# First pass: the projection product moves from the Vector engine to GpSimd, with a whole-bank PSUM copy on the Scalar engine

A Trainium2 kernel in raw Bass, reviewed for correctness before it was run.

## The reference

~~~python
import numpy as np
import jax
import jax.numpy as jnp
def _softmax(x, axis=-1):
    return jax.nn.softmax(x, axis=axis)
def _gelu(x):
    return jax.nn.gelu(x, approximate=True)
def _silu(x):
    return jax.nn.silu(x)
def _sigmoid(x):
    return jax.nn.sigmoid(x)
def _layernorm(x, axis=-1, eps=1e-5):
    m = jnp.mean(x, axis=axis, keepdims=True)
    v = jnp.var(x, axis=axis, keepdims=True)
    return (x - m) / jnp.sqrt(v + eps)
def _scatter_add(tgt, idx, src, axis=0):
    return tgt.at[idx].add(src)
def _segment_sum(src, seg, n):
    return jax.ops.segment_sum(src, seg, n)
kernel_name = 'mk_metaformer_d1_conv_nhwc128_5be36a'
def setup_inputs(seed: int = 0):
    np.random.seed(seed)
    _w = jnp.asarray
    def _rec_inputs():
        import jax
        import jax.numpy as jnp
        _gk = jax.random.key(seed)
        x = -0.000125 + 0.9999 * jax.random.normal(jax.random.fold_in(_gk, 1), (1, 512, 512, 128), jnp.float32)
        return x
    x = _rec_inputs()
    def _L0_conv_setup():
        import jax, jax.numpy as jnp
        import numpy as np
        EPS = 1e-05
        def _ln(x, g, b):
            m = jnp.mean(x, axis=-1, keepdims=True)
            v = jnp.var(x, axis=-1, keepdims=True)
            return (x - m) / jnp.sqrt(v + EPS) * g + b
        key = jax.random.key(seed)
        ks = jax.random.split(key, 16)
        B, N, CZ, C = (1, 512, 128, 16)
        s_cz = 1.0 / np.sqrt(CZ)
        s_c = 1.0 / np.sqrt(C)
        def lin(k, fan_in, shape):
            return jax.random.uniform(k, shape, jnp.float32, -1.0, 1.0) / np.sqrt(fan_in)
        return {'x': jax.random.normal(ks[0], (B, N, N, CZ), jnp.float32), 'Wa1': lin(ks[1], CZ, (CZ, C)), 'ba1': lin(ks[2], CZ, (C,)), 'Wa2': lin(ks[3], CZ, (CZ, C)), 'ba2': lin(ks[4], CZ, (C,)), 'Wb1': lin(ks[5], CZ, (CZ, C)), 'bb1': lin(ks[6], CZ, (C,)), 'Wb2': lin(ks[7], CZ, (CZ, C)), 'bb2': lin(ks[8], CZ, (C,)), 'ln2_g': jnp.ones((C,), jnp.float32), 'ln2_b': jnp.zeros((C,), jnp.float32), 'Wg': lin(ks[9], CZ, (CZ, CZ)), 'bg': lin(ks[10], CZ, (CZ,)), 'Wz': lin(ks[11], C, (C, CZ)), 'bz': lin(ks[12], C, (CZ,))}
    _L0_conv_all = _L0_conv_setup()
    _L0_conv_in = {k: v for k, v in _L0_conv_all.items() if k in ('Wa1', 'ba1', 'Wa2', 'ba2', 'Wb1', 'bb1', 'Wb2', 'bb2', 'ln2_g', 'ln2_b', 'Wg', 'bg', 'Wz', 'bz', )}
    del _L0_conv_all
    def _L0_ffn_setup():
        import jax, jax.numpy as jnp
        import numpy as np
        B, S, D, E, H, O, K = (512, 2048, 128, 64, 512, 128, 8)
        key = jax.random.key(seed)
        k0, k1, k2, k3 = jax.random.split(key, 4)
        x = jax.random.normal(k0, (B, S, D), dtype=jnp.float32)
        gate_w = jax.random.normal(k1, (E, D), dtype=jnp.float32) * (1.0 / np.sqrt(D))
        gate_b = jnp.zeros((E,), dtype=jnp.float32)
        weight1 = jax.random.uniform(k2, (E, D + 1, H), dtype=jnp.float32, minval=-1.0, maxval=1.0) * (1.0 / np.sqrt(D + 1))
        weight2 = jax.random.uniform(k3, (E, H + 1, O), dtype=jnp.float32, minval=-1.0, maxval=1.0) * (1.0 / np.sqrt(H + 1))
        return {'x': x, 'gate_w': gate_w, 'gate_b': gate_b, 'weight1': weight1, 'weight2': weight2}
    _L0_ffn_all = _L0_ffn_setup()
    _L0_ffn_in = {k: v for k, v in _L0_ffn_all.items() if k in ('gate_w', 'gate_b', 'weight1', 'weight2', )}
    del _L0_ffn_all
    return {
        "x": x,
        "L0_conv_Wa1": _L0_conv_in["Wa1"],
        "L0_conv_ba1": _L0_conv_in["ba1"],
        "L0_conv_Wa2": _L0_conv_in["Wa2"],
        "L0_conv_ba2": _L0_conv_in["ba2"],
        "L0_conv_Wb1": _L0_conv_in["Wb1"],
        "L0_conv_bb1": _L0_conv_in["bb1"],
        "L0_conv_Wb2": _L0_conv_in["Wb2"],
        "L0_conv_bb2": _L0_conv_in["bb2"],
        "L0_conv_ln2_g": _L0_conv_in["ln2_g"],
        "L0_conv_ln2_b": _L0_conv_in["ln2_b"],
        "L0_conv_Wg": _L0_conv_in["Wg"],
        "L0_conv_bg": _L0_conv_in["bg"],
        "L0_conv_Wz": _L0_conv_in["Wz"],
        "L0_conv_bz": _L0_conv_in["bz"],
        "L0_ffn_gate_w": _L0_ffn_in["gate_w"],
        "L0_ffn_gate_b": _L0_ffn_in["gate_b"],
        "L0_ffn_weight1": _L0_ffn_in["weight1"],
        "L0_ffn_weight2": _L0_ffn_in["weight2"],
    }
def reference(x, L0_conv_Wa1, L0_conv_ba1, L0_conv_Wa2, L0_conv_ba2, L0_conv_Wb1, L0_conv_bb1, L0_conv_Wb2, L0_conv_bb2, L0_conv_ln2_g, L0_conv_ln2_b, L0_conv_Wg, L0_conv_bg, L0_conv_Wz, L0_conv_bz, L0_ffn_gate_w, L0_ffn_gate_b, L0_ffn_weight1, L0_ffn_weight2):
    import jax
    import jax.numpy as jnp
    def _L0_conv_ref(x, Wa1, ba1, Wa2, ba2, Wb1, bb1, Wb2, bb2, ln2_g, ln2_b, Wg, bg, Wz, bz):
        import jax, jax.numpy as jnp
        import numpy as np
        EPS = 1e-05
        def _ln(x, g, b):
            m = jnp.mean(x, axis=-1, keepdims=True)
            v = jnp.var(x, axis=-1, keepdims=True)
            return (x - m) / jnp.sqrt(v + EPS) * g + b
        direction = 'outgoing'
        a = jax.nn.sigmoid((x @ Wa1 + ba1) * (x @ Wa2 + ba2))
        b = jax.nn.sigmoid((x @ Wb1 + bb1) * (x @ Wb2 + bb2))
        if direction == 'incoming':
            a = jnp.swapaxes(a, 1, 2)
            b = jnp.swapaxes(b, 1, 2)
        g = jax.nn.sigmoid(x @ Wg + bg)
        z = jnp.einsum('bikc,bkjc->bijc', a, b)
        return g * (_ln(z, ln2_g, ln2_b) @ Wz + bz)
    def _L0_ffn_ref(x, gate_w, gate_b, weight1, weight2):
        import jax, jax.numpy as jnp
        import numpy as np
        B, S, D, E, H, O, K = (512, 2048, 128, 64, 512, 128, 8)
        Bn, Sn, Dn = x.shape
        logits = jnp.einsum('bsd,ed->bse', x, gate_w) + gate_b
        probs = jax.nn.softmax(logits, axis=1)
        vals, idx = jax.lax.top_k(probs.transpose(0, 2, 1), K)
        topv = vals.transpose(0, 2, 1)
        topi = idx.transpose(0, 2, 1)
        flat_idx = topi.reshape(Bn, K * E)
        gathered = jnp.take_along_axis(x, flat_idx[:, :, None], axis=1)
        gathered = gathered.reshape(Bn, K, E, Dn)
        pooled = jnp.einsum('bked,bke->bed', gathered, topv)
        ones = jnp.ones((E, Bn, 1), dtype=x.dtype)
        h = jnp.concatenate([pooled.transpose(1, 0, 2), ones], axis=-1)
        h = jax.nn.gelu(jnp.einsum('ebd,edh->ebh', h, weight1), approximate=False)
        h = jnp.concatenate([h, ones], axis=-1)
        out = jnp.einsum('ebh,eho->ebo', h, weight2)
        out = out.transpose(1, 0, 2)
        weighted = jnp.einsum('beo,bke->bkeo', out, topv).reshape(Bn, K * E, O)
        outputs = jnp.zeros((Bn, Sn, O), dtype=x.dtype)
        outputs = outputs.at[jnp.arange(Bn)[:, None], flat_idx].add(weighted)
        return outputs
    def _gn(v, G=32, eps=1e-5):
        B_, H_, W_, C_ = v.shape
        g = v.reshape(B_, H_, W_, G, C_ // G)
        m = jnp.mean(g, axis=(1, 2, 4), keepdims=True)
        s = jnp.var(g, axis=(1, 2, 4), keepdims=True)
        return ((g - m) / jnp.sqrt(s + eps)).reshape(v.shape)
    def _ln_c(v, eps=1e-6):
        m = jnp.mean(v, axis=-1, keepdims=True)
        s = jnp.var(v, axis=-1, keepdims=True)
        return (v - m) / jnp.sqrt(s + eps)
    def _ln_t(v, eps=1e-5):
        m = jnp.mean(v, axis=-1, keepdims=True)
        s = jnp.var(v, axis=-1, keepdims=True)
        return (v - m) / jnp.sqrt(s + eps)
    def _to_tokens(v):
        B_, H_, W_, C_ = v.shape
        return v.reshape(B_, H_ * W_, C_)
    def _from_tokens(t, like):
        return t.reshape(like.shape)
    x = x + _L0_conv_ref(_ln_c(x), L0_conv_Wa1, L0_conv_ba1, L0_conv_Wa2, L0_conv_ba2, L0_conv_Wb1, L0_conv_bb1, L0_conv_Wb2, L0_conv_bb2, L0_conv_ln2_g, L0_conv_ln2_b, L0_conv_Wg, L0_conv_bg, L0_conv_Wz, L0_conv_bz)
    t = _to_tokens(x)
    t = t + _L0_ffn_ref(_ln_t(t), L0_ffn_gate_w, L0_ffn_gate_b, L0_ffn_weight1, L0_ffn_weight2)
    x = _from_tokens(t, x)
    return x
_drawn_inputs = setup_inputs
def setup_inputs(seed=0):
    import zlib
    import numpy as np
    out = dict(_drawn_inputs(seed))
    spreads = {'L0_conv_ln2_g': (1.0, 0.2), 'L0_conv_ln2_b': (0.0, 0.326), 'L0_ffn_gate_b': (0.0, 0.1)}
    factors = {'L0_conv_ba2': 3.431,
     'L0_conv_bb2': 3.527,
     'L0_conv_bg': 8.0,
     'L0_ffn_gate_w': 8.0,
     'L0_ffn_weight1': 8.0,
     'L0_ffn_weight2': 8.0}
    for name, (base, spread) in spreads.items():
        noise = np.random.default_rng([zlib.crc32(name.encode()), seed]).standard_normal(out[name].shape)
        drawn = base * np.exp(spread * noise) if base else spread * noise
        out[name] = jnp.asarray(drawn.astype(out[name].dtype))
    for name, factor in factors.items():
        out[name] = (out[name] * factor).astype(out[name].dtype)
    return out
~~~

## The kernel before

This version passed the check below.

Parts that the change does not touch are left out, as marked.

~~~python
import math
from contextlib import ExitStack
import concourse.bass as bass
from concourse import mybir
F32 = mybir.dt.float32
I32 = mybir.dt.int32
U32 = mybir.dt.uint32
ALU = mybir.AluOpType
ACT = mybir.ActivationFunctionType
AX = mybir.AxisListType
P = 128
CZ = 128
C = 16
E = 64
HID = 512
K = 8
EPS_C = 1e-6
EPS_T = 1e-5
RSQRT_MAGIC = 0x5F3759DF
ROOT_CZ = math.sqrt(CZ)
GT = 8
GU = 8
BATCH = 4
BT = BATCH * GT
QT = 4
QU = 8
RT = QU * QT
QB2 = 4
SLAB = 256
def since(eng, sem, value):
    if not (isinstance(value, int) and value <= 0):
        eng.wait_ge(sem, value)
def build(nc, x, Wa1, ba1, Wa2, ba2, Wb1, bb1, Wb2, bb2, ln2_g, ln2_b, Wg, bg, Wz, bz,
          gate_w, gate_b, weight1, weight2, out):
    N = x.shape[1]
    LN = N.bit_length() - 1
    NBLK = N // P
    GB = N // GT
    NG = NBLK * GB
    LGB = GB.bit_length() - 1
    NQ = NG * GT // QT
    QB = N // QT
    LQB = QB.bit_length() - 1
    NSLAB = NBLK * (N // SLAB)
    SB = N // SLAB
    LSB = SB.bit_length() - 1
    QS = SLAB // QT
    RS = QS // QU
    NROUND = NQ // QU
    NBATCH = NG // BATCH
    NW = 4 * C + CZ + E
    EG = 8
    EC = E // EG
    NCH = NG
# ... lines 55 to 58 left out
    a_dram = nc.dram_tensor("a_dram", (NBATCH, P, C, BT), F32, kind="Internal").ap()
    a_slab = a_dram.rearrange("(b t) p c s -> b p t c s", b=NBLK)
    norm_dram = nc.dram_tensor("norm_dram", (NBATCH, P, 2, BT), F32, kind="Internal").ap()
    norm_slab = norm_dram.rearrange("(h t) p k s -> h p t k s", h=NSLAB)
    cand_dram = nc.dram_tensor("cand_dram", (P, NCH, K + 1), F32, kind="Internal").ap()
    place_dram = nc.dram_tensor("place_dram", (P, NCH, K), U32, kind="Internal").ap()
    place_cells = place_dram.rearrange("p n k -> (p n k)").unsqueeze(1)
    ctx = ExitStack()
    with ctx:
        def sb(name, shape, dt=F32):
            return ctx.enter_context(nc.sbuf_tensor(name, shape, dt))
        def sem(name):
            return ctx.enter_context(nc.semaphore(name))
        b_flat = sb("b_flat", [P, max(NBLK * C * N, E * HID)])
        b_all = b_flat[:, 0:NBLK * C * N].rearrange("p (b c j) -> p b c j", b=NBLK, c=C)
        ident = sb("ident", [P, P])
        w_proj = sb("w_proj", [P, 4 * C])
        w_gate = sb("w_gate", [P, CZ])
        w_exp = sb("w_exp", [P, E])
        w_z = sb("w_z", [P, GT, CZ])
        ARENA = 19016
        arena = sb("arena", [P, ARENA])
        top = [0]
        def carve(*shape):
            n = math.prod(shape)
            v = arena[:, top[0]:top[0] + n]
            top[0] += n
            assert top[0] <= ARENA, top[0]
            names = [f"d{i}" for i in range(len(shape))]
            return v.rearrange(f"p ({' '.join(names)}) -> p {' '.join(names)}",
                               **{m: s for m, s in zip(names[1:], shape[1:])})
        x_in = carve(GU, GT, CZ)
        xT1 = carve(2, GT * P)
        half1 = carve(4, GT, 2 * C)
        prod1 = carve(4, GT, 2 * C)
        a_out = carve(2, C, BT)
        norm1 = carve(2, 4, BT)
        stdT = carve(2, BATCH, P)
        bias1 = carve(GT, 4 * C)
        st1 = carve(BT, 6)
        tmp1 = carve(6, BT)
        w_raw = carve(NW)
        bg_row = carve(CZ)
        bias_rep = carve(4 * C)
        ones_row = carve(P)
        neg_mean = carve(P)
        gw_raw = carve(CZ)
        wz_raw = carve(CZ)
        wz_bias = carve(CZ)
        wz_fold = carve(CZ)
        bz_row = carve(CZ)
        ln2_col = carve(2)
# ... lines 111 to 188 left out
        psum = ctx.enter_context(nc.psum_tensor("psum", [P, 8, 512], F32))
        weights_in = sem("weights_in")
        filled = sem("filled")
        setup_pe = sem("setup_pe")
        setup_dve = sem("setup_dve")
        weights_ready = sem("weights_ready")
        pool_gate = sem("pool_gate")
        act_gate = sem("act_gate")
        dve_gate = sem("dve_gate")
        sp_gate = sem("sp_gate")
        x_loaded = [sem(f"x_loaded{i}") for i in range(GU)]
        bn_done = sem("bn_done")
        dev_ready = sem("dev_ready")
        norm_ready = sem("norm_ready")
        xt_psum = sem("xt_psum")
        xt_ready = sem("xt_ready")
        std_psum = sem("std_psum")
        std_ready = sem("std_ready")
        proj_ready = sem("proj_ready")
        half_ready = sem("half_ready")
        prod_ready = sem("prod_ready")
        scaled = sem("scaled")
        ab_ready = sem("ab_ready")
        a_stored = [sem(f"a_stored{i}") for i in range(2)]
        norm_stored = [sem(f"norm_stored{i}") for i in range(2)]
        xq_loaded = [sem(f"xq_loaded{i}") for i in range(QU)]
        y_stored = [sem(f"y_stored{i}") for i in range(QU)]
        a_loaded = [sem(f"a_loaded{i}") for i in range(2)]
        norm_loaded = sem("norm_loaded")
        norm_copied = sem("norm_copied")
        at_psum = sem("at_psum")
        at_ready = sem("at_ready")
        z_psum = sem("z_psum")
        z_ready = sem("z_ready")
        z_squared = sem("z_squared")
        z_summed = sem("z_summed")
        zn_ready = sem("zn_ready")
        znt_psum = sem("znt_psum")
# ... lines 227 to 278 left out
        block = ctx.enter_context(nc.Block())
        def runs(edge, u, lag):
            return edge is None or (u >= lag if edge == "first" else u < lag)
        def rounds(eng, n, body):
            body(0, "first")
            with eng.Fori(1, n) as r:
                body(r, None)
            body(n, "last")
        def slabs(eng, fill, body, last_body=None, first_body=None):
            def slab(h, start, body):
                at = h * RS
                if start == 0 and first_body:
                    first_body(at, h, 0, None)
                    start = 1
# ... lines 293 to 316 left out
        WEIGHT_DMAS = 5 + 4 + 1 + 2 + 1 + 1 + 3 * GT
        @block.sync
        def _(sp):
            for g in range(GU):
                sp.dma_start(x_in[:, g], x_groups[0, g]).then_inc(x_loaded[g], 16)
            for i, w in enumerate((Wa1, Wb1, Wa2, Wb2)):
                sp.dma_start(w_raw[:, i * C:(i + 1) * C], w).then_inc(weights_in, 16)
# ... lines 324 to 331 left out
            sp.dma_start(bz_row[0:1, :], bz.unsqueeze(0)).then_inc(weights_in, 16)
            with sp.Fori(1, NG // GU) as r:
                for u in range(GU):
                    n = r * GU + u
                    sp.wait_ge(xt_psum, n - GU + 1)
                    sp.wait_ge(bn_done, n - GU + 1)
                    sp.sem_inc(sp_gate, 1)
                    sp.dma_start(x_in[:, u], x_groups[group_at(n)]).then_inc(x_loaded[u], 16)
                    if u % BATCH == BATCH - 1:
                        par = u // BATCH
                        sp.wait_ge(norm_ready, r * 2 - 1 + par)
                        sp.sem_inc(sp_gate, 1)
                        sp.dma_start(norm_dram[r * 2 - 2 + par], norm1[:, par, 0:2]).then_inc(norm_stored[par], 16)
            for par in range(2):
                sp.wait_ge(norm_ready, NBATCH - 1 + par)
                sp.dma_start(norm_dram[NBATCH - 2 + par], norm1[:, par, 0:2]).then_inc(norm_stored[par], 16)
            sp.wait_ge(ab_ready, NG)
            for par in range(2):
                sp.wait_ge(norm_stored[par], NBATCH // 2 * 16)
                sp.wait_ge(a_stored[par], NBATCH // 2 * 16)
            load_a(sp, 0, 0)
            load_a(sp, 0, 1)
            def fill(h):
                since(sp, norm_copied, h * RS)
                sp.sem_inc(sp_gate, 1)
                sp.dma_start(norm_s, norm_slab[h]).then_inc(norm_loaded, 16)
            def body(r, h, rr, edge):
                for u in range(QU):
                    m = r * QU + u
                    if runs(edge, u, 7):
                        q, v = m - 7, (u - 7) % QU
                        sp.wait_ge(y_ready, q + 1)
                        sp.sem_inc(sp_gate, 1)
                        sp.dma_start(out_quads[quad_at(q)], xq[:, v]).then_inc(y_stored[v], 16)
                    if edge == "last":
                        continue
                    if edge is None:
                        sp.wait_ge(y_psum, m - QU + 1)
                        sp.wait_ge(ybn_done, m - QU + 1)
                        sp.sem_inc(sp_gate, 1)
                        sp.wait_ge(y_stored[u], r * 16)
                        sp.sem_inc(sp_gate, 1)
                    sp.dma_start(xq[:, u], x_quads[quad_at(m)]).then_inc(xq_loaded[u], 16)
            slabs(sp, fill, body)
# ... lines 376 to 390 left out
                             weight2[c * EG:(c + 1) * EG, 0:HID, :].rearrange("e (p g) o -> p e g o", g=4)
                             ).then_inc(w2_in[c], 16)
        @block.gpsimd
        def _(pool):
            G = nc.gpsimd
            G.memset(ident[:, :], 0.0).then_inc(filled, 1)
            G.memset(blockmean, 1.0 / C).then_inc(filled, 1)
            G.memset(ones_row, 1.0 / CZ).then_inc(filled, 1)
            G.memset(neg_mean, -1.0 / CZ).then_inc(filled, 1)
            pool.wait_ge(filled, 4)
            G.affine_select(out=ident[:, :], in_=ident[:, :], compare_op=ALU.not_equal, fill=1.0,
                            base=0, pattern=[[-1, P]], channel_multiplier=1).then_inc(filled, 1)
            bm = blockmean.rearrange("p (j c) -> p j c", c=C)
            G.affine_select(out=bm, in_=bm, compare_op=ALU.is_ge, fill=0.0, base=0,
                            pattern=[[-C, GT], [0, C]], channel_multiplier=1).then_inc(filled, 1)
            pool.wait_ge(filled, 6)
            G.affine_select(out=bm, in_=bm, compare_op=ALU.is_ge, fill=0.0, base=C - 1,
                            pattern=[[C, GT], [0, C]], channel_multiplier=-1).then_inc(filled, 1)
            with pool.Fori(0, NG // GU) as r:
                for u in range(GU):
                    par, i = u // BATCH, (u % BATCH) * GT
                    pool.wait_ge(prod_ready, r * GU + u + 1)
                    G.tensor_tensor(prod1[:, u % 4], prod1[:, u % 4],
                                    norm1[:, par, 3, i:i + GT].unsqueeze(2).to_broadcast([P, GT, 2 * C]),
                                    ALU.mult).then_inc(scaled, 1)
            pool.wait_ge(ab_ready, NG)
            def normalise_x(r, h, rr, u, m):
                if u == 0:
                    pool.wait_ge(norm_loaded, (h + 1) * 16)
                    since(pool, xq_norm, m)
                    pool.sem_inc(pool_gate, 1)
                    G.tensor_copy(norm_r, norm_s[:, rr]).then_inc(norm_copied, 1)
                    pool.wait_ge(norm_copied, r + 1)
                    pool.sem_inc(pool_gate, 1)
                pool.wait_ge(xq_loaded[u], (r + 1) * 16)
                since(pool, xq_psum, m - 1)
                pool.sem_inc(pool_gate, 1)
                for t in range(QT):
                    i = u * QT + t
                    last = G.tensor_scalar(xh2[:, u % 2, t], xq[:, u, t], norm_r[:, 0, i:i + 1],
                                           norm_r[:, 1, i:i + 1], ALU.mult, ALU.add)
                last.then_inc(xq_norm, 1)
            def body(r, h, rr, edge):
                for u in range(QU):
                    m = r * QU + u
                    if edge != "last":
                        normalise_x(r, h, rr, u, m)
                    if runs(edge, u, 4):
                        q, v = m - 4, (u - 4) % QU
                        pool.wait_ge(gated, q + 1)
                        G.tensor_tensor(xq[:, v], xq[:, v], gate[:, v % 4], ALU.add).then_inc(y_ready, 1)
            slabs(pool, lambda h: None, body)
            pool.drain()
            pool.sem_inc(ends, 1)
            pool.wait_ge(ends, 4)
            G.iota(iota16.bitcast(I32), pattern=[[1, 2 * K]], base=0, channel_multiplier=0).then_inc(tail_pool, 1)
            G.iota(base_col.bitcast(I32), pattern=[[0, 1]], base=0, channel_multiplier=NCH * K).then_inc(tail_pool, 1)
            G.memset(ones_m, 1.0).then_inc(tail_pool, 1)
            G.memset(before, 1.0).then_inc(tail_pool, 1)
            pool.wait_ge(tail_pool, 4)
            G.affine_select(out=before, in_=before, compare_op=ALU.is_gt, fill=0.0,
                            base=0, pattern=[[1, P]], channel_multiplier=-1).then_inc(tail_pool, 1)
            pool.wait_ge(cell_ready, 1)
            for k in range(K):
                pool.indirect_dma_start(out=place_got[:, k:k + 1], out_offset=None, in_=place_cells,
                                        in_offset=bass.IndirectOffsetOnAxis(ap=cell[:, k:k + 1], axis=0)
                                        ).then_inc(places_in, 16)
            pool.wait_ge(tok_ready, 1)
            for k in range(K // 2):
                pool.indirect_dma_start(out=rows[:, k], out_offset=None, in_=out_rows,
                                        in_offset=bass.IndirectOffsetOnAxis(ap=tok_u[:, k:k + 1], axis=0)
                                        ).then_inc(rows_in, 16)
            G.memset(pooled1, 0.0).then_inc(cleared, 1)
            G.memset(hidden4, 0.0).then_inc(cleared, 1)
            pool.wait_ge(final_ready, 1)
            for k in range(K // 2):
                pool.indirect_dma_start(out=out_rows,
                                        out_offset=bass.IndirectOffsetOnAxis(ap=tok_w[:, k:k + 1], axis=0),
                                        in_=rows[:, k], in_offset=None, bounds_check=N * N - 1, oob_is_err=False
                                        ).then_inc(rows_out, 16)
            pool.wait_ge(rows_out, 16 * K // 2)
        @block.scalar
        def _(act):
            A = nc.scalar
# ... lines 475 to 477 left out
                act.dma_start(ln2_col[j * C:(j + 1) * C, 1:2], ln2_b.unsqueeze(1)).then_inc(weights_in, 16)
            def first_round(r, edge):
                for u in range(GU):
                    n = r * GU + u
                    if edge != "last":
                        if u % BATCH == 0:
                            batch = r * 2 + u // BATCH
                            act.wait_ge(std_psum, batch + 1)
                            A.activation(stdT[0:GT, u // BATCH], psum[0:GT, 7, :].rearrange("p (b q) -> p b q", b=BATCH),
                                         ACT.Copy).then_inc(std_ready, 1)
                        act.wait_ge(xt_psum, n + 1)
                        since(act, proj_ready, n - 1)
                        A.activation(xT1[:, u % 2, :], psum[:, 2 * (u % 2):2 * (u % 2) + 2, :],
                                     ACT.Copy).then_inc(xt_ready, 1)
                    if runs(edge, u, 2):
                        m, v = n - 2, (u - 2) % GU
                        act.wait_ge(proj_ready, m + 1)
                        since(act, prod_ready, m - 3)
                        pr = psum[:, 4 + v % 4, :].rearrange("p (t c) -> p t c", t=GT)
                        A.activation(half1[:, v % 4], pr[:, :, 0:2 * C], ACT.Copy).then_inc(half_ready, 1)
                    if runs(edge, u, 4):
                        m, v = n - 4, (u - 4) % GU
                        par = v // BATCH
                        act.wait_ge(scaled, m + 1)
                        if v % BATCH == 0:
                            since(act, a_stored[par], (r if u >= 4 else r - 1) * 16)
                        act.sem_inc(act_gate, 1)
                        col = (v % BATCH) * GT
                        A.activation(a_out[:, par, :, col:col + GT].rearrange("p c s -> p s c"),
                                     prod1[:, v % 4, :, 0:C], ACT.Sigmoid)
                        blk, g = group_at(m)
                        A.activation(b_all[:, blk, :, bass.ds(g * GT, GT)].rearrange("p c s -> p s c"),
                                     prod1[:, v % 4, :, C:2 * C], ACT.Sigmoid).then_inc(ab_ready, 1)
                        if v % BATCH == BATCH - 1:
                            act.wait_ge(ab_ready, m + 1)
                            act.sem_inc(act_gate, 1)
                            act.dma_start(a_dram[((m - (BATCH - 1)) >> 2) & (NBATCH - 1)],
                                          a_out[:, par]).then_inc(a_stored[par], 16)
            rounds(act, NG // GU, first_round)
            def square(h, c):
                act.wait_ge(z_ready, h * C + c + 1)
                since(act, z_summed, h * (C - 1) + c - 2)
                act.sem_inc(act_gate, 1)
                A.activation(z_sq[c % 2], z[:, c, :], ACT.Square).then_inc(z_squared, 1)
            def fill(h):
                for c in range(C):
                    act.wait_ge(at_psum, h * C + c + 1)
                    since(act, z_psum, h * C + c - 1)
                    act.sem_inc(act_gate, 1)
                    A.activation(aT[:, c % 2], psum[:, 7 * (c % 2), 0:NBLK * P].rearrange("p (k i) -> p k i", k=NBLK),
                                 ACT.Copy).then_inc(at_ready, 1)
                    if c % 2 == 1:
                        ahead = c // 2 + 2
                        if ahead < C // 2:
                            load_a(act, h, ahead)
                        elif not (isinstance(h, int) and h == NSLAB - 1):
                            load_a(act, h + 1, ahead - C // 2)
                    if c >= 3:
                        square(h, c - 2)
                square(h, C - 2)
                square(h, C - 1)
                if isinstance(h, int) and h == NSLAB - 1:
                    act.wait_ge(z_psum, NSLAB * C)
            def body(r, h, rr, edge, brings_w1=False):
                for u in range(QU):
# ... lines 543 to 546 left out
                    if edge != "last":
                        act.wait_ge(xq_psum, n + 1)
                        since(act, g_psum, n - 1)
                        A.activation(xT2[:, u % 2], psum[:, 0, :], ACT.Copy).then_inc(xqt_ready, 1)
                    if runs(edge, u, 1):
                        q, v = n - 1, (u - 1) % QU
                        act.wait_ge(g_psum, q + 1)
                        since(act, y_ready, q - 3)
                        A.activation(gate[:, v % 4], psum[:, 2, :].rearrange("p (t c) -> p t c", t=QT),
                                     ACT.Tanh, scale=0.5).then_inc(gate_ready, 1)
                    if u == 1 and edge != "last":
                        act.wait_ge(znt_psum, r + 1)
                        A.activation(znT, psum[:, 1, 0:RT * C].rearrange("p (g i) -> p g i", i=P),
                                     ACT.Copy, bias=1.0).then_inc(znt_ready, 1)
                    if runs(edge, u, 5):
                        q = n - 5
                        act.wait_ge(y_psum, q + 1)
                        since(act, l_psum, q)
                        A.activation(yT, psum[:, 1, :], ACT.Copy).then_inc(yt_ready, 1)
                    if u % 2 == 1 and edge != "first":
                        s, k = u // 2, (r - 1) * (QU // 2) + u // 2
                        since(act, cand_stored, (r - 1) * 32)
                        act.wait_ge(cand_done, k + 1)
                        act.sem_inc(act_gate, 1)
                        A.activation(psum[:, 7, :], psum[:, 7, :], ACT.Exp, bias=negmax[:, s],
                                     accum_out=cand[:, s, K:K + 1]).then_inc(exp_done, 1)
                        if u == QU - 1:
                            act.wait_ge(exp_done, r * (QU // 2))
                            act.sem_inc(act_gate, 1)
                            at = bass.ds((r - 1) * (QU // 2), QU // 2)
                            act.dma_start(cand_dram[:, at, :], cand).then_inc(cand_stored, 16)
# ... lines 578 to 581 left out
            act.wait_ge(cand_stored, NROUND * 32)
            act.sem_inc(ends, 1)
            act.wait_ge(neg_ready, 1)
            A.activation(ex_all, cand_v.rearrange("p (n k) -> p n k", k=K)[:, :, 0], ACT.Exp, bias=mine[:, 2 * K:2 * K + 1]).then_inc(ex_ready, 1)
# ... lines 586 to 591 left out
        def _(dve):
            V = nc.vector
# ... lines 594 to 624 left out
                    V.scalar_tensor_tensor(t, t, -0.5, v, ALU.mult, ALU.mult)
                    V.drain()
                    V.scalar_tensor_tensor(y, t, 1.5, y, ALU.add, ALU.mult)
                V.drain()
            def scales(st, tmp, root, eps, twice_mean=None):
                even, odd = st[:, :, 1], st[:, :, 4]
                V.drain()
                V.tensor_tensor(tmp[:, 0], even, odd, ALU.subtract)
                V.scalar_tensor_tensor(tmp[:, 2], st[:, :, 2], CZ * eps, st[:, :, 5], ALU.add, ALU.add)
                if twice_mean is not None:
                    V.tensor_tensor(twice_mean, even, odd, ALU.add)
                V.drain()
                V.scalar_tensor_tensor(tmp[:, 3], tmp[:, 0], CZ / 4.0, tmp[:, 0], ALU.mult, ALU.mult)
                V.drain()
                V.tensor_tensor(tmp[:, 1], tmp[:, 2], tmp[:, 3], ALU.add)
                V.drain()
                rsqrt(tmp[:, 1], root, tmp[:, 2])
            root1, mean1 = tmp1[:, 4], tmp1[:, 5]
            def first_round(r, edge):
                for u in range(GU):
                    n = r * GU + u
                    par = u // BATCH
                    if edge != "last":
                        dve.wait_ge(x_loaded[u], (r + 1) * 16)
                        for t in range(GT):
                            last = V.bn_stats(st1[:, (u % BATCH) * GT + t], x_in[:, u, t])
                        last.then_inc(bn_done, 1)
                    ends_batch = u % BATCH == BATCH - 1 and edge != "last"
                    if ends_batch:
                        scale, shift, std, scale2 = (norm1[:, par, i] for i in range(4))
                        scales(st1, tmp1, root1, EPS_C, mean1)
                        since(dve, std_psum, r * 2 + par - 1)
                        dve.sem_inc(dve_gate, 1)
                        V.scalar_tensor_tensor(std, tmp1[:, 1], 1 / ROOT_CZ, root1, ALU.mult, ALU.mult
                                               ).then_inc(dev_ready, 1)
                    if runs(edge, u, 8):
                        m, v = n - 8, u
                        dve.wait_ge(half_ready, m + 1)
                        since(dve, ab_ready, m - min(u, 3))
                        pr = psum[:, 4 + v % 4, :].rearrange("p (t c) -> p t c", t=GT)
                        V.tensor_tensor(prod1[:, v % 4], half1[:, v % 4], pr[:, :, 2 * C:4 * C],
                                        ALU.mult).then_inc(prod_ready, 1)
                    if ends_batch:
                        since(dve, norm_stored[par], r * 16)
                        since(dve, scaled, n - GU + 1)
                        dve.sem_inc(dve_gate, 1)
                        V.scalar_tensor_tensor(scale2, root1, float(CZ), root1, ALU.mult, ALU.mult)
                        V.tensor_scalar(scale, root1, ROOT_CZ, None, ALU.mult)
                        V.scalar_tensor_tensor(tmp1[:, 3], mean1, -0.5 * ROOT_CZ, root1, ALU.mult, ALU.mult)
                        V.drain()
                        V.tensor_scalar(shift, tmp1[:, 3], 1.0, None, ALU.add).then_inc(norm_ready, 1)
            rounds(dve, NG // GU, first_round)
            dve.wait_ge(ab_ready, NG)
            def fill(h):
                for c in range(C + 1):
                    if c < C:
                        dve.wait_ge(z_psum, h * C + c + 1)
                    if c == 0:
                        V.tensor_copy(z[:, 0, :], psum[:, 1, 0:SLAB]).then_inc(z_ready, 1)
                    elif c < C:
                        V.tensor_tensor(z[:, c, :], psum[:, 1 + c % 2, 0:SLAB], z[:, 0, :], ALU.subtract
                                        ).then_inc(z_ready, 1)
                    V.drain()
                    if c == 1:
                        V.tensor_copy(z_sum, z[:, 1, :])
                    elif 1 < c < C:
                        V.tensor_tensor(z_sum, z_sum, z[:, c, :], ALU.add)
                    if c >= 2:
                        dve.wait_ge(z_squared, h * (C - 1) + c - 1)
                        if c == 2:
# ... lines 695 to 706 left out
            def body(r, h, rr, edge, opens_slab=False):
                for u in range(QU):
                    n = r * QU + u
                    if u % 2 == 0 and edge != "first":
                        k = (r - 1) * (QU // 2) + u // 2
                        dve.wait_ge(l_psum, n - 6)
                        since(dve, lt_psum, k)
                        root = yroot[:, u // 4, (u // 2 % 2) * 2 * QT:(u // 2 % 2 + 1) * 2 * QT]
                        V.scalar_tensor_tensor(logit, psum[:, 6 - 3 * (u // 2 % 2), :].rearrange("p (t e) -> p t e", e=E), ROOT_CZ,
                                               root.unsqueeze(2).to_broadcast([P, 2 * QT, E]),
                                               ALU.mult, ALU.mult).then_inc(logit_ready, 1)
                    if runs(edge, u, 3):
                        q, v = n - 3, (u - 3) % QU
                        dve.wait_ge(gate_ready, q + 1)
                        dve.wait_ge(h_psum, q + 1)
                        V.scalar_tensor_tensor(gate[:, v % 4], gate[:, v % 4], 1.0,
                                               psum[:, 4 + v % 2, :].rearrange("p (t c) -> p t c", t=QT),
                                               ALU.add, ALU.mult).then_inc(gated, 1)
                    if runs(edge, u, 4):
                        q, v = n - 4, (u - 4) % QU
                        dve.wait_ge(y_ready, q + 1)
                        for t in range(QT):
                            last = V.bn_stats(st2[:, v % QB2 * QT + t], xq[:, v, t])
                        last.then_inc(ybn_done, 1)
                    if u % 2 == 1 and edge != "first":
                        s, k = u // 2, (r - 1) * (QU // 2) + u // 2
                        dve.wait_ge(lt_psum, k + 1)
                        since(dve, cand_stored, (r - 1) * 32)
                        dve.sem_inc(dve_gate, 1)
                        V.max(out=cand[:, s, 0:K], in_=psum[:, 7, :])
                        V.drain()
                        V.tensor_scalar(negmax[:, s], cand[:, s, 0:1], -1.0, None, ALU.mult)
                        V.max_index(out=place[:, s], in_max=cand[:, s, 0:K], in_values=psum[:, 7, :])
                        V.drain().then_inc(cand_done, 1)
                    if u == 0 and edge != "last":
                        if opens_slab or edge == "first":
                            finish_z()
# ... lines 744 to 748 left out
                        V.tensor_tensor(zn, zn, z_scale[:, at].unsqueeze(2).to_broadcast([P, RT, C]),
                                        ALU.mult).then_inc(zn_ready, 1)
                    if u % QB2 == 3 and runs(edge, u, 4):
                        scales(st2, tmp2, yroot[:, (u - 4) % QU // QB2], EPS_T)
            def first_body(r, h, rr, edge):
# ... lines 754 to 851 left out
            for k in range(K // 2):
                V.bn_stats(st3[:, k], rows[:, k])
            scales(st3, tmp3, tmp3[:, 4], EPS_T, tmp3[:, 5])
            V.tensor_scalar(norm3[:, 0], tmp3[:, 4], ROOT_CZ, None, ALU.mult)
# ... lines 856 to 867 left out
            dve.wait_ge(count_psum, 1)
            V.tensor_scalar(tok_wf, psum[:, 5, 0:K // 2], 1.0, float(2 * N * N), ALU.min, ALU.mult)
            V.drain()
            V.tensor_tensor(tok_wf, tok_wf, got[:, 0], ALU.add)
# ... lines 872 to 896 left out
        def _(pe):
            PE = nc.tensor
            pe.wait_ge(weights_in, 16 * WEIGHT_DMAS)
            pe.wait_ge(filled, 7)
            PE.transpose(psum[:, 0, 0:E], gw_raw[0:E, :], ident[0:E, 0:E]).then_inc(setup_pe, 1)
            pe.wait_ge(setup_dve, 1)
            PE.matmul(psum[:, 1, 0:NW], neg_mean, w_raw, start=True, stop=False)
            PE.matmul(psum[:, 1, 4 * C:4 * C + CZ], ones_row[0:1, :], bg_row[0:1, :],
                      start=False, stop=True).then_inc(setup_pe, 1)
            PE.matmul(psum[:, 2, 0:CZ], blockmean, wz_bias, start=True, stop=False)
            PE.matmul(psum[:, 2, 0:CZ], ones_row[0:1, :], bz_row[0:1, :], start=False, stop=True).then_inc(setup_pe, 1)
            pe.wait_ge(weights_ready, 1)
            def first_round(r, edge):
                for u in range(GU):
                    n = r * GU + u
                    if u % BATCH == 0 and edge != "last":
                        par = u // BATCH
                        pe.wait_ge(dev_ready, r * 2 + par + 1)
                        since(pe, prod_ready, n - 4)
                        for g in range(BATCH):
                            last = PE.transpose(psum[0:GT, 7, g * P:(g + 1) * P],
                                                norm1[:, par, 2, g * GT:(g + 1) * GT], ident[:, :])
                        last.then_inc(std_psum, 1)
                    loads, projects = edge != "last", runs(edge, u, 2)
                    m, v = n - 2, (u - 2) % GU
                    if loads:
                        pe.wait_ge(x_loaded[u], (r + 1) * 16)
                        since(pe, xt_ready, n - 1)
                    if projects:
                        pe.wait_ge(xt_ready, m + 1)
                        since(pe, prod_ready, m - 3)
                        pe.wait_ge(std_ready, r * 2 + ((u - 1) // BATCH + 1 if loads else 0))
                        PE.matmul(psum[:, 4 + v % 4, :], stdT[0:GT, v // BATCH, v % BATCH], bias1[0:GT].rearrange("p t c -> p (t c)"),
                                  start=True, stop=False)
                    for t in range(GT):
                        if loads:
                            xt = PE.transpose(psum[:, 2 * (u % 2) + t // 4, (t % 4) * P:(t % 4 + 1) * P],
                                              x_in[:, u, t], ident[:, :])
                        if projects:
                            pr = PE.matmul(psum[:, 4 + v % 4, t * 4 * C:(t + 1) * 4 * C],
                                           xT1[:, v % 2, t * P:(t + 1) * P], w_proj[:, :],
                                           start=False, stop=(t == GT - 1))
                    if loads:
                        xt.then_inc(xt_psum, 1)
                    if projects:
                        pr.then_inc(proj_ready, 1)
            rounds(pe, NG // GU, first_round)
            pe.wait_ge(ab_ready, NG)
            def fill(h):
                since(pe, xqt_ready, h * QS)
# ... lines 947 to 967 left out
            def body(r, h, rr, edge):
                for u in range(QU):
                    n = r * QU + u
                    if u % 2 == 1 and edge != "first":
                        k = (r - 1) * (QU // 2) + u // 2
                        pe.wait_ge(logit_ready, k + 1)
# ... lines 974 to 979 left out
                    if edge != "last":
# ... lines 981 to 984 left out
                        last.then_inc(xq_psum, 1)
                    if runs(edge, u, 1):
                        q, v = n - 1, (u - 1) % QU
                        if u == 0 and edge is None:
                            pe.wait_ge(z_ready, (h + 1) * C)
                        if u == 1 and edge == "first":
                            pe.wait_ge(z_ready, C)
                        pe.wait_ge(xqt_ready, q + 1)
# ... lines 993 to 996 left out
                        last.then_inc(g_psum, 1)
                    if runs(edge, u, 2):
                        q, v = n - 2, (u - 2) % QU
                        if u == 2:
                            pe.wait_ge(znt_ready, r + 1)
                        since(pe, gated, q - 1)
                        PE.matmul(psum[:, 4 + v % 2, :], znT[:, v // 2],
                                  w_z[:, (v % 2) * QT:(v % 2 + 1) * QT, :].rearrange("p t c -> p (t c)"),
                                  start=True, stop=True).then_inc(h_psum, 1)
                    if u == 1 and edge != "last":
                        pe.wait_ge(zn_ready, r + 1)
                        if edge is None:
# ... lines 1009 to 1079 left out
_INS = ["x", "L0_conv_Wa1", "L0_conv_ba1", "L0_conv_Wa2", "L0_conv_ba2", "L0_conv_Wb1", "L0_conv_bb1",
        "L0_conv_Wb2", "L0_conv_bb2", "L0_conv_ln2_g", "L0_conv_ln2_b", "L0_conv_Wg", "L0_conv_bg",
        "L0_conv_Wz", "L0_conv_bz", "L0_ffn_gate_w", "L0_ffn_gate_b", "L0_ffn_weight1", "L0_ffn_weight2"]
def kernel(**inputs):
# ... lines 1084 to 1089 left out
    for name in _INS:
        a = _np.ascontiguousarray(inputs[name])
        arrays[f"in_{name}_dram"] = a
        args.append(nc.dram_tensor(f"in_{name}_dram", a.shape, _mybir.dt.from_np(a.dtype), kind="ExternalInput").ap())
    shape = inputs["x"].shape
    args.append(nc.dram_tensor("out_0_dram", shape, _mybir.dt.from_np(_np.dtype("float32")), kind="ExternalOutput").ap())
# ... lines 1096 to 1099 left out
~~~

## The change

The change takes the product of the two projection halves off the Vector engine, which then does only statistics and scales in the first pass. The Scalar engine copies the whole projection bank from PSUM into `proj1`. GpSimd multiplies the two halves into `prod1` and then applies the per-token scale. PSUM banks are released to the Tensor engine by the copy (`proj_copied`), and the Vector engine's lagged "last" round disappears.

~~~diff
--- before.py
+++ after.py
@@ -88,9 +88,9 @@
             return v.rearrange(f"p ({' '.join(names)}) -> p {' '.join(names)}",
                                **{m: s for m, s in zip(names[1:], shape[1:])})
         x_in = carve(GU, GT, CZ)
         xT1 = carve(2, GT * P)
-        half1 = carve(4, GT, 2 * C)
+        proj1 = carve(4, GT, 4 * C)
         prod1 = carve(4, GT, 2 * C)
         a_out = carve(2, C, BT)
         norm1 = carve(2, 4, BT)
         stdT = carve(2, BATCH, P)
@@ -204,9 +204,9 @@
         xt_ready = sem("xt_ready")
         std_psum = sem("std_psum")
         std_ready = sem("std_ready")
         proj_ready = sem("proj_ready")
-        half_ready = sem("half_ready")
+        proj_copied = sem("proj_copied")
         prod_ready = sem("prod_ready")
         scaled = sem("scaled")
         ab_ready = sem("ab_ready")
         a_stored = [sem(f"a_stored{i}") for i in range(2)]
@@ -405,15 +405,26 @@
                             pattern=[[-C, GT], [0, C]], channel_multiplier=1).then_inc(filled, 1)
             pool.wait_ge(filled, 6)
             G.affine_select(out=bm, in_=bm, compare_op=ALU.is_ge, fill=0.0, base=C - 1,
                             pattern=[[C, GT], [0, C]], channel_multiplier=-1).then_inc(filled, 1)
-            with pool.Fori(0, NG // GU) as r:
+            def first_round(r):
                 for u in range(GU):
+                    m = r * GU + u
                     par, i = u // BATCH, (u % BATCH) * GT
-                    pool.wait_ge(prod_ready, r * GU + u + 1)
+                    pool.wait_ge(proj_copied, m + 1)
+                    since(pool, ab_ready, m - 3)
+                    pool.sem_inc(pool_gate, 1)
+                    G.tensor_tensor(prod1[:, u % 4], proj1[:, u % 4, :, 0:2 * C], proj1[:, u % 4, :, 2 * C:4 * C],
+                                    ALU.mult).then_inc(prod_ready, 1)
+                    pool.wait_ge(norm_ready, r * 2 + par + 1)
+                    pool.wait_ge(prod_ready, m + 1)
+                    pool.sem_inc(pool_gate, 1)
                     G.tensor_tensor(prod1[:, u % 4], prod1[:, u % 4],
                                     norm1[:, par, 3, i:i + GT].unsqueeze(2).to_broadcast([P, GT, 2 * C]),
                                     ALU.mult).then_inc(scaled, 1)
+            first_round(0)
+            with pool.Fori(1, NG // GU) as r:
+                first_round(r)
             pool.wait_ge(ab_ready, NG)
             def normalise_x(r, h, rr, u, m):
                 if u == 0:
                     pool.wait_ge(norm_loaded, (h + 1) * 16)
@@ -492,10 +503,10 @@
                     if runs(edge, u, 2):
                         m, v = n - 2, (u - 2) % GU
                         act.wait_ge(proj_ready, m + 1)
                         since(act, prod_ready, m - 3)
-                        pr = psum[:, 4 + v % 4, :].rearrange("p (t c) -> p t c", t=GT)
-                        A.activation(half1[:, v % 4], pr[:, :, 0:2 * C], ACT.Copy).then_inc(half_ready, 1)
+                        A.activation(proj1[:, v % 4], psum[:, 4 + v % 4, :].rearrange("p (t c) -> p t c", t=GT),
+                                     ACT.Copy).then_inc(proj_copied, 1)
                     if runs(edge, u, 4):
                         m, v = n - 4, (u - 4) % GU
                         par = v // BATCH
                         act.wait_ge(scaled, m + 1)
@@ -639,42 +650,34 @@
                 V.tensor_tensor(tmp[:, 1], tmp[:, 2], tmp[:, 3], ALU.add)
                 V.drain()
                 rsqrt(tmp[:, 1], root, tmp[:, 2])
             root1, mean1 = tmp1[:, 4], tmp1[:, 5]
-            def first_round(r, edge):
+            def first_round(r):
                 for u in range(GU):
                     n = r * GU + u
                     par = u // BATCH
-                    if edge != "last":
-                        dve.wait_ge(x_loaded[u], (r + 1) * 16)
-                        for t in range(GT):
-                            last = V.bn_stats(st1[:, (u % BATCH) * GT + t], x_in[:, u, t])
-                        last.then_inc(bn_done, 1)
-                    ends_batch = u % BATCH == BATCH - 1 and edge != "last"
-                    if ends_batch:
+                    dve.wait_ge(x_loaded[u], (r + 1) * 16)
+                    for t in range(GT):
+                        last = V.bn_stats(st1[:, (u % BATCH) * GT + t], x_in[:, u, t])
+                    last.then_inc(bn_done, 1)
+                    if u % BATCH == BATCH - 1:
                         scale, shift, std, scale2 = (norm1[:, par, i] for i in range(4))
                         scales(st1, tmp1, root1, EPS_C, mean1)
                         since(dve, std_psum, r * 2 + par - 1)
                         dve.sem_inc(dve_gate, 1)
                         V.scalar_tensor_tensor(std, tmp1[:, 1], 1 / ROOT_CZ, root1, ALU.mult, ALU.mult
                                                ).then_inc(dev_ready, 1)
-                    if runs(edge, u, 8):
-                        m, v = n - 8, u
-                        dve.wait_ge(half_ready, m + 1)
-                        since(dve, ab_ready, m - min(u, 3))
-                        pr = psum[:, 4 + v % 4, :].rearrange("p (t c) -> p t c", t=GT)
-                        V.tensor_tensor(prod1[:, v % 4], half1[:, v % 4], pr[:, :, 2 * C:4 * C],
-                                        ALU.mult).then_inc(prod_ready, 1)
-                    if ends_batch:
                         since(dve, norm_stored[par], r * 16)
                         since(dve, scaled, n - GU + 1)
                         dve.sem_inc(dve_gate, 1)
                         V.scalar_tensor_tensor(scale2, root1, float(CZ), root1, ALU.mult, ALU.mult)
                         V.tensor_scalar(scale, root1, ROOT_CZ, None, ALU.mult)
                         V.scalar_tensor_tensor(tmp1[:, 3], mean1, -0.5 * ROOT_CZ, root1, ALU.mult, ALU.mult)
                         V.drain()
                         V.tensor_scalar(shift, tmp1[:, 3], 1.0, None, ALU.add).then_inc(norm_ready, 1)
-            rounds(dve, NG // GU, first_round)
+            first_round(0)
+            with dve.Fori(1, NG // GU) as r:
+                first_round(r)
             dve.wait_ge(ab_ready, NG)
             def fill(h):
                 for c in range(C + 1):
                     if c < C:
@@ -911,9 +914,9 @@
                     n = r * GU + u
                     if u % BATCH == 0 and edge != "last":
                         par = u // BATCH
                         pe.wait_ge(dev_ready, r * 2 + par + 1)
-                        since(pe, prod_ready, n - 4)
+                        since(pe, proj_copied, n - 4)
                         for g in range(BATCH):
                             last = PE.transpose(psum[0:GT, 7, g * P:(g + 1) * P],
                                                 norm1[:, par, 2, g * GT:(g + 1) * GT], ident[:, :])
                         last.then_inc(std_psum, 1)
@@ -923,9 +926,9 @@
                         pe.wait_ge(x_loaded[u], (r + 1) * 16)
                         since(pe, xt_ready, n - 1)
                     if projects:
                         pe.wait_ge(xt_ready, m + 1)
-                        since(pe, prod_ready, m - 3)
+                        since(pe, proj_copied, m - 3)
                         pe.wait_ge(std_ready, r * 2 + ((u - 1) // BATCH + 1 if loads else 0))
                         PE.matmul(psum[:, 4 + v % 4, :], stdT[0:GT, v // BATCH, v % BATCH], bias1[0:GT].rearrange("p t c -> p (t c)"),
                                   start=True, stop=False)
                     for t in range(GT):
~~~

## The check

The check is the build for the chip, then a run in the instruction-level simulator with its race detector on. The run must end, and the outputs must be finite and agree with the reference within bounds. The ways it can end:

A. it passes
B. a data race: two accesses to the same memory (SBUF, PSUM or DRAM) that nothing orders, a PSUM bank conflict among them
C. a semaphore race: a wait that different increments can meet, or an increment or clear that is not ordered with a wait and can change what the wait sees
D. deadlock or hang: instructions wait on each other for ever, whether the build finds the cycle, the simulator stops, or the run times out
E. NaN or inf turns up in an output or on the way
F. wrong values: finite, but they differ from the reference by more than the check allows
G. a read of memory that was never written or still holds another tile's data, or an access out of bounds
H. the build refuses the kernel: no space, an operand or instruction that the hardware rules do not allow, or a check of the builder such as low-precision accumulation
I. the chip stops the program with an error

## The review, before the run

Sizes: N = 512 gives NG = 256 groups, 32 rounds of GU = 8, and NBATCH = 64 batches of four groups.

**PSUM banks 4 to 7.** PE writes bank `4 + v % 4`, and ACT's copy into `proj1` is now the only reader. Reuse for group m needs the copy of m-4, and `since(pe, proj_copied, m - 3)` asks for exactly that. Bank 7 also takes the std transposes at n % 4 == 0. By then PE has projected up to n-3, so the last bank-7 projection is n-5, and `since(pe, proj_copied, n - 4)` covers its copy. The next bank-7 projection comes at u = 1 or 5, behind the `std_ready` wait for that batch. DVE no longer touches these banks. GpSimd reads only SBUF, which it must, because the Trainium skill's page "PSUM — Partial Sum Buffer" gives it no PSUM access.

**proj1, four slots.** ACT writes and Pool reads. RAW is ordered by `pool.wait_ge(proj_copied, m + 1)`. WAR is ordered by `since(act, prod_ready, m - 3)`, which means the product of m-4 is done.

**prod1, four slots.** Pool writes the product, Pool scales it in place, and ACT reads it in two sigmoids. Slot reuse waits on `since(pool, ab_ready, m - 3)`, the sigmoids of m-4. The increment is on the second sigmoid, after the first in the same queue. Product to scale is ordered by Pool's own `pool.wait_ge(prod_ready, m + 1)`. The page "GPSIMD Engine Reference" warns that consecutive Pool instructions are no barrier between cores; this wait is explicit and the work is per partition anyway.

**norm1[:, par, 3].** This is the ordering the move could have lost, because DVE's product used to imply that `scale2` was written. Pool now waits `norm_ready, r * 2 + par + 1`, the count for batch 2r+par. The increment sits on `shift`, after a `V.drain()` that follows `scale2`. The overwrite one round later waits `since(dve, scaled, n - GU + 1)`: at n = 11 that is 4, groups 0 to 3.

**Counts.** `proj_copied` gets 256 from ACT (lag 2, with u < 2 in the last round). `prod_ready` and `scaled` get 256 each from Pool: 8 from `first_round(0)` plus 31 × 8. `norm_ready` gets 64 from DVE. Each has a single incrementing engine. `pool_gate` is never waited on. Negative values occur only with integer r = 0, where `since` drops them.

**Deadlock.** At ACT step n the sigmoid needs `scaled` for group n-4. That needs its copy (ACT step n-2), the sigmoid of n-8 (step n-4), and `norm_ready` of batch n//4 - 1. That batch needs x loads freed by transposes no later than group n-9, and `scaled` only through two batches earlier. The std wait at step n needs x through n+3, hence the transpose of n-5, and DVE's previous batch, hence `scaled` for n-9 and the norm store SP issues after loading n-1. Every edge points back to earlier work. The drain round uses the same waits.

**DVE hazards after the removal.** The product was not a spacer between dependent operations. `root1` and `mean1` are drained inside `scales`, `tmp1[:, 3]` is drained before `shift`, and the next `scales` opens with a drain.

**Phase change.** `ab_ready` = NG follows every copy, product, scale and norm write. SP also waits for both sets of stores before the first `load_a`.

**Shapes and values.** The bank is [P, 8, 64] with columns Wa1, Wb1, Wa2, Wb2, so `0:2C` times `2C:4C` gives a1·a2 and b1·b2. All is fp32, as before.

**Space, the least certain place.** `proj1` adds 1024 floats. The visible first-phase carves sum to 17858, and `blockmean`, if it is carved there, makes 17986 against `ARENA = 19016`. The remaining carves are not shown; a first phase already near the limit would trip the assert. The limit looks set by the second phase, with `z` and `xq` at 4096 each and `gate` at 2048.

Chances: A 91%, B 3%, C 1%, D 2%, E 0.5%, F 1%, G 0.5%, H 1%, I 0%.

Forecast: A

## The result

The version passed the check.

## Why

The product used to run on DVE, so DVE's program order supplied one ordering free of charge: `scale2` before the product. The move holds because that ordering now has its own semaphore wait, and because each ring is released with the right count for its new last reader.

**The per-token scale.** Before, DVE formed the product of group n-8 in a later round than the one that wrote that group's `scale2`. Pool's wait on `prod_ready` therefore also covered `norm1[:, par, 3]`. Now Pool makes the product itself and that implication is gone. `pool.wait_ge(norm_ready, r * 2 + par + 1)` replaces it: group 0 waits for 1, group 4 for 2, group 8 for 3. The increment sits on `shift`, behind a `V.drain()` that follows `scale2`. Without this wait Pool could scale with an unwritten row in the first round, or with the values of two batches earlier afterwards. The reverse direction is `since(dve, scaled, n - GU + 1)`: at n = 11 it asks for 4, groups 0 to 3, whose scale operations are the last readers of that half's `scale2` row.

**The in-place scale.** Both Pool operations touch `prod1[:, u % 4]`. `pool.wait_ge(prod_ready, m + 1)` orders the second after the first. The cross-engine wait on `prod_ready` in the old loop became a same-engine wait. Deleting it as redundant would have removed the only explicit order between the two.

**The slots of `prod1`.** `since(pool, ab_ready, m - 3)` asks for the sigmoids of group m-4, the slot's previous readers. Group 4 waits for 1. ACT's queue also places the sigmoids of group 0 (step 4) before the copy of group 4 (step 6) that Pool's product waits for, so this wait makes explicit an order that the queue already suggests.

**The slots of `proj1`.** ACT writes, with `since(act, prod_ready, m - 3)` for the product of m-4, and Pool reads after `pool.wait_ge(proj_copied, m + 1)`.

**PSUM banks 4 to 7.** The copy is now the last reader of a projection, so PE's two waits moved to `proj_copied`. Reuse of a bank by group m needs m-4 copied, which is `m - 3`. For the std transposes at n % 4 == 0 the last projection in bank 7 is n-5, and `n - 4` covers its copy. Leaving them on `prod_ready` would have stayed safe by order, since the product follows the copy, but would have held banks longer.

**Counts.** Pool gives 8 + 31 × 8 = 256 increments to `prod_ready` and to `scaled`. ACT gives 256 to `proj_copied`. DVE's removed "last" round had no loads, only products. Had it been kept with the new body, it would have waited for `x_loaded[u]` at 33 × 16, which no load reaches.

**Waits that must end.** The furthest look-ahead is the std wait: PE step n needs the statistics of group n+3, whose load waits for the transpose of n-5. DVE's preceding batch needs `scaled` only up to group n-9. Both are already behind PE and ACT at that step.

**Space and values.** The extra 1024 floats fit, since the build went through; lines that place the second phase in the arena are left out above. The halves are the same fp32 columns as before.

The pass does not show which of these waits are strictly necessary: no version with one removed was run. It also does not say how close the values lie to the bound, nor whether the move saves time.

## On a chip

Values and ordering rest on the semaphore waits quoted above, but no chip run is shown. By the SBUF page of the Trainium skill, Pool operations that read SBUF can block against DVE instructions with two SBUF inputs or in a two-port mode, so the heavier Pool load may change timing without changing results. Nothing shown settles how the real ScalarE sigmoid compares with the simulated one.

## The review in hindsight

The forecast was right. The deciding step was the `norm1[:, par, 3]` paragraph: it named the order that "DVE's product used to imply", then found the explicit `norm_ready` wait, its count and the drain before the increment, and checked the overwrite with n = 11. Working out n-5 for the shared bank 7 and m-4 for each ring closed the other places where a lag could have been off by one.

The review left space as its least certain item and gave the build 1%; its visible sum of 17858 floats is correct, and the rest of the layout is left out above, so that could not be taken further. The deadlock paragraph reaches the right conclusion and follows the std wait, the x loads and the norm stores.

## What to carry to other kernels

When an operation moves to another engine, list every ordering that the old engine's program order gave it, including writes of side operands such as scales, and find a wait for each. Recount the release of every ring by its new last reader: which group's slot is reused, and what count that reader has then reached. When a lagged drain round is dropped or added, sum the increments over all rounds against the final wait. On GpSimd, keep an explicit wait between an operation and a following one that reads its output.
